# A change to a kernel

A Trainium2 kernel in raw Bass. Each change is traced through the code before it is run; then its result is given, and at the end why.

## The inputs

From the reference program:

~~~python
kernel_name = 'mk_perceiver_d4_seqx_r8_d1c990'
~~~

The reference program's inputs, by name, type and shape:

~~~text
x: float32 [1, 64, 256]
ctx_2048: float32 [1, 6272, 256]
mask_BxS2_ff1: float32 [1, 6272]
mask_BxSx4224_bf0: bool [1, 64, 528]
L0_xattn_Wq: float32 [256, 256]
L0_xattn_bq: float32 [256]
L0_xattn_Wk: float32 [256, 256]
L0_xattn_bk: float32 [256]
L0_xattn_Wv: float32 [256, 256]
L0_xattn_bv: float32 [256]
L0_xattn_Wqf: float32 [64, 16]
L0_xattn_Wkf: float32 [64, 16]
L0_xattn_Wo: float32 [256, 256]
L0_xattn_bo: float32 [256]
L0_attn_Wqkv: float32 [256, 768]
L0_attn_bqkv: float32 [768]
L0_attn_Wo: float32 [256, 256]
L0_attn_bo: float32 [256]
L0_ffn_router_weight: float32 [8, 256]
L0_ffn_sh_gate: float32 [1024, 256]
L0_ffn_sh_up: float32 [1024, 256]
L0_ffn_sh_down: float32 [256, 1024]
L0_ffn_r_gate: float32 [128, 256]
L0_ffn_r_up: float32 [128, 256]
L0_ffn_r_down: float32 [256, 128]
L1_xattn_Wq: float32 [256, 256]
L1_xattn_bq: float32 [256]
L1_xattn_Wkv: float32 [256, 512]
L1_xattn_bkv: float32 [512]
L1_xattn_Wp: float32 [256, 256]
L1_xattn_bp: float32 [256]
L1_attn_w_qkv: float32 [256, 768]
L1_attn_b_qkv: float32 [768]
L1_attn_w_out: float32 [256, 256]
L1_attn_b_out: float32 [256]
L1_ffn_gate_weight: float32 [8, 256]
L1_ffn_gate_lora_A: float32 [16, 256]
L1_ffn_gate_lora_B: float32 [8, 16]
L1_ffn_gate_up_proj: float32 [8, 256, 256]
L1_ffn_down_proj: float32 [8, 128, 256]
L1_ffn_gup_lora_A: float32 [8, 16, 256]
L1_ffn_gup_lora_B: float32 [8, 256, 16]
L1_ffn_down_lora_A: float32 [8, 16, 128]
L1_ffn_down_lora_B: float32 [8, 256, 16]
L2_xattn_ln_w: float32 [256]
L2_xattn_ln_b: float32 [256]
L2_xattn_wq: float32 [2048, 256]
L2_xattn_wq_scale: float32 []
L2_xattn_q_in_scale: float32 [256]
L2_xattn_wqx: float32 [2048, 256]
L2_xattn_wqx_scale: float32 []
L2_xattn_qx_in_scale: float32 [256]
L2_xattn_wk: float32 [1024, 256]
L2_xattn_wk_scale: float32 []
L2_xattn_k_in_scale: float32 [256]
L2_xattn_wv: float32 [1024, 256]
L2_xattn_wv_scale: float32 []
L2_xattn_v_in_scale: float32 [256]
L2_xattn_w_kv_x: float32 [2048, 256]
L2_xattn_qln_w: float32 [128]
L2_xattn_qln_b: float32 [128]
L2_xattn_kln_w: float32 [128]
L2_xattn_kln_b: float32 [128]
L2_xattn_qxln_w: float32 [128]
L2_xattn_qxln_b: float32 [128]
L2_xattn_kxln_w: float32 [128]
L2_xattn_kxln_b: float32 [128]
L2_xattn_wproj: float32 [256, 4096]
L2_xattn_proj_w_scale: float32 []
L2_xattn_proj_in_scale: float32 []
L2_xattn_proj_smooth: float32 [4096]
L2_attn_Wq: float32 [256, 256]
L2_attn_bq: float32 [256]
L2_attn_Wk: float32 [64, 256]
L2_attn_bk: float32 [64]
L2_attn_Wv: float32 [64, 256]
L2_attn_bv: float32 [64]
L2_attn_Wo: float32 [256, 256]
L2_attn_bo: float32 [256]
L2_ffn_ln1_w: float32 [256]
L2_ffn_ln2_w: float32 [256]
L2_ffn_Wq: float32 [256, 256]
L2_ffn_Wk: float32 [256, 256]
L2_ffn_Wv: float32 [256, 256]
L2_ffn_Wo: float32 [256, 256]
L2_ffn_A: float32 [256, 16]
L2_ffn_B: float32 [16, 1024]
L2_ffn_W_in_base: float32 [1024, 256]
L2_ffn_W_up_base: float32 [1024, 256]
L2_ffn_W_down: float32 [256, 1024]
L3_xattn_wq: float32 [256, 256]
L3_xattn_wk: float32 [256, 256]
L3_xattn_wv: float32 [256, 256]
L3_xattn_wo: float32 [256, 256]
L3_attn_Wq: float32 [256, 256]
L3_attn_bq: float32 [256]
L3_attn_Wk: float32 [256, 256]
L3_attn_bk: float32 [256]
L3_attn_Wv: float32 [256, 256]
L3_attn_bv: float32 [256]
L3_attn_convq_w: float32 [256, 1, 3]
L3_attn_convq_b: float32 [256]
L3_attn_convk_w: float32 [256, 1, 3]
L3_attn_convk_b: float32 [256]
L3_attn_ssm_kernel: float32 [256, 256]
L3_attn_D_skip: float32 [256]
L3_attn_Wo: float32 [256, 256]
L3_attn_bo: float32 [256]
L3_ffn_shared_w1: float32 [2, 256, 176]
L3_ffn_shared_b1: float32 [2, 176]
L3_ffn_shared_w2: float32 [2, 176, 256]
L3_ffn_shared_b2: float32 [2, 256]
L3_ffn_routed_w1: float32 [16, 256, 176]
L3_ffn_routed_b1: float32 [16, 176]
L3_ffn_routed_w2: float32 [16, 176, 256]
L3_ffn_routed_b2: float32 [16, 256]
L3_ffn_centroids: float32 [16, 256]
L3_ffn_bias: float32 [16]
~~~

## The kernel

This version passes the check below. Parts that the changes do not touch are left out, as marked.

~~~python
from contextlib import ExitStack
import numpy as np
import concourse.bass as bass
from concourse import mybir
ALU = mybir.AluOpType
ACT = mybir.ActivationFunctionType
AX = mybir.AxisListType.X
F32 = mybir.dt.float32
BF16 = mybir.dt.bfloat16
U32 = mybir.dt.uint32
T = 64
D = 256
KT = D // 128
SK = 6272
TILE = 128
NT = SK // TILE
SUB = 4
CHUNK = SUB * TILE
TWO = 2 * TILE
NC = -(-NT // SUB)
X3_PAIRS = NC // 2
SCORED = 12
PARTS = NT // SCORED
PROB_GROUPS = PARTS
LAST_IN = 2
X1_TILES = tuple(SCORED + (b == LAST_IN) for b in range(PARTS))
X1_FROM = tuple(TILE * sum(X1_TILES[:b]) for b in range(PARTS))
NH = 16
HD = 16
PAIRS = NH // 2
FD = 64
GROUPS = 8
GD = 128
NQ = 2 * GROUPS
# ... lines 35 to 40 left out
MAGIC = 12582912.0
# ... lines 42 to 47 stand in the diff
    return TILE * subs(c)
def span(c):
    return slice(CHUNK * c, CHUNK * c + width(c))
# ... lines 51 to 100 left out
def pack_piece(name, a):
    tr = lambda n: k_major(np.ascontiguousarray(a[n].T))
    cat = lambda *p: np.concatenate(p, 1)
    last = int(name[-1]) if name[-1].isdigit() else 0
    half = lambda n, i: k_major(np.ascontiguousarray(a[n][1024 * i:1024 * (i + 1)].T))
# ... lines 106 to 168 left out
    if name.startswith("f3_up"):
        _, first, end = F3_UP[last]
# ... lines 171 to 175 left out
    _, first, end = F3_DOWN[last]
# ... lines 177 to 262 left out
def perceiver(nc, io, first=0, last=11):
# ... lines 264 to 270 left out
    piece_from, at = {}, 0
    for s, n, w in PIECES:
        piece_from[n] = at
        at += w
    with ExitStack() as stack:
# ... lines 276 to 278 left out
        shared = {
# ... lines 280 to 309 left out
# ... lines 310 to 315 stand in the diff
        }
        shared_by = {name: by for by, signals in shared.items() for name, _, _ in signals}
        def sem(name):
            name = shared_by.get(name, name)
            if name not in sems:
                sems[name] = stack.enter_context(nc.semaphore(name))
            return sems[name]
        def since(name, n):
            for other, s, times in shared[shared_by[name]]:
                if other == name:
                    return n
                if runs(s):
                    n = n + times
# ... lines 329 to 332 left out
        ring = sb("ring", [128, NSLOT, SLOT])
# ... lines 334 to 344 left out
        S = sb("S", [128, SK])
# ... lines 346 to 349 left out
        x2_keys = sb("x2_keys", [128, 2, CHUNK])
        x2_probsT = sb("x2_probsT", [TILE, 2, 512])
        x2_q = sb("x2_q", [128, 128])
        ps = stack.enter_context(nc.psum_tensor("ps", [128, 8, 512], F32))
        psf = ps[:, :, :].rearrange("p b n -> p (b n)")
        def bank(b, n=512, p=128):
            return ps[0:p, b, 0:n]
# ... lines 357 to 365 left out
        def scratch(a, n, p=128):
            return S[0:p, a:a + n]
        def cut(ap, *dims):
            if len(dims) == 2:
                return ap.rearrange("p (a b) -> p a b", a=dims[0])
            return ap.rearrange("p (a b c) -> p a b c", a=dims[0], b=dims[1])
        def spread(ap, axis, n):
            shape = list(ap.shape)
            return ap.unsqueeze(axis).broadcast_to(shape[:axis] + [n] + shape[axis:])
# ... lines 375 to 381 left out
        def weights_here(eng, name):
            n = piece_no[name]
            if n in late:
                eng.wait_ge(sem("weights_late"), 16 * (late.index(n) + 1))
                return
            eng.wait_ge(sem(f"weights_in{n % NSLOT}"), 16 * (n // NSLOT + 1))
        weights_used = sem("weights_used")
        steps = {"dve": 0, "act": 0, "pool": 0}
        def link(eng, name, ins):
            steps[name] += 1
            ins.then_inc(sem(name + "_step"), 1)
            eng.wait_ge(sem(name + "_step"), steps[name])
        def busy(pe, n, b):
            product = C("ident").bitcast(BF16)
            moving = consts[:, 0:256].bitcast(BF16)
            for _ in range(n):
                pe.matmul(ps[:, b, :], product[:, 0:128], moving, start=True, stop=True)
        norms = [n for s in range(12) if runs(s) for n in {6: [6.5], 8: [8.5, 8]}.get(s, [s])]
# ... lines 400 to 405 stand in the diff
        def norm_scale(dve, n, out):
            dve.wait_ge(sem("rstd_ready"), norm_no[n] + 1)
            dve.tensor_scalar(out[:, :], x[:, :], moments[:, 0:1], rstd[:, 0:1], ALU.subtract, ALU.mult).then_inc(sem("norm_ready"), 1)
# ... lines 409 to 414 left out
        def norm_centred_vector(dve, n, meanwhile=None):
            norm_moments(dve)
            dve.tensor_scalar(xn[:, :], x[:, :], moments[:, 0:1], None, ALU.subtract).then_inc(sem("norm_ready"), 1)
# ... lines 418 to 425 left out
        def norm_pool(pool, n):
# ... lines 427 to 430 left out
# ... lines 431 to 442 stand in the diff
                ins = pe.transpose(ps[:, 7, k * T:(k + 1) * T], src[:, k * 128:(k + 1) * 128], C("ident")[0:T, 0:T])
            ins.then_inc(sem("normT_psum"), 1)
        def norm_scalar(act, n):
            act.wait_ge(sem("normT_psum"), transposed_no[n] + 1)
            act.copy(xnT[:, :, 0, :], cut(bank(7, KT * T), KT, T)).then_inc(sem("normT_ready"), 1)
        def normT_here(eng, n):
            eng.wait_ge(sem("normT_ready"), transposed_no[n] + 1)
# ... lines 450 to 452 left out
            pool.tensor_tensor(x[:, :], x[:, :], R(name), ALU.add).then_inc(sem("x_biased"), 1)
        def residual_vector(dve, s, product, ready):
            dve.wait_ge(*ready)
            if s in biased:
                dve.wait_ge(sem("x_biased"), biased.index(s) + 1)
            link(dve, "dve", dve.tensor_tensor(x[:, :], x[:, :], product, ALU.add))
# ... lines 459 to 465 stand in the diff
                ins = pe.transpose(ps[:, 7, n * T:(n + 1) * T], src[:, n * 128:(n + 1) * 128], C("ident")[0:T, 0:T])
            ins.then_inc(sem("attendedT_psum"), 1)
            project_out(pe, s, w, piece)
        def project_out(pe, s, w, piece=None):
            k = outs.index(s)
# ... lines 471 to 519 left out
        def mha_tensor(pe, s, n, meanwhile=None):
# ... lines 521 to 543 left out
            if masked:
                for c in range(2):
# ... lines 546 to 552 stand in the diff
                ins.then_inc(sem("mha_qkT_psum"), 1)
                busy(pe, BUSY_MHA[s][1], 4)
            for c in range(2):
                pe.wait_ge(sem("mha_keys_ready"), 2 * u + c + 1)
                for half in range(2):
                    part = keys[:, half, mha_part(g, c), :].rearrange("p h t -> p (h t)")
                    ins = pe.matmul(ps[rows_of(half), m_scores_bank[c], 0:g // 2 * T], m_qT[:, half, :], part, start=not masked, stop=True,
                                    skip_group_check=True)
                ins.then_inc(sem("mha_scores_psum"), 1)
# ... lines 562 to 568 stand in the diff
                    a = g // 2 * c + 2 * j
# ... lines 570 to 581 left out
            pe.wait_ge(sem("attended"), outs.index(s) + 1)
            pe.transpose(ps[:, 7, 0:128], m_attended, C("ident")).then_inc(sem("attendedT_psum"), 1)
            (project_dims if s == 8 else project_out)(pe, s, w[:, 1536:2048], MHA[s]["piece"])
        def mha_vector(dve, s):
# ... lines 586 to 626 left out
            else:
# ... lines 628 to 632 left out
                if m["rope"]:
                    link(dve, "dve", ins)
                    table, half = C(m["rope"][0]), m["rope"][1]
# ... lines 636 to 679 left out
        def self_attention(s, bias):
# ... lines 681 to 683 left out
            def dve_(dve):
# ... lines 685 to 695 left out
                residual_vector(dve, s, bank(6, D, T), (sem("projected"), outs.index(s) + 1))
# ... lines 697 to 705 stand in the diff
                mha_pool(pool, s)
# ... lines 707 to 738 left out
        def f0_tensor(pe):
# ... lines 740 to 762 left out
            busy(pe, 2, 4)
            pe.wait_ge(sem("f0_hT"), since("f0_hT", 1))
# ... lines 765 to 770 stand in the diff
        def silu_vector(dve, act, g, u, done):
            link(dve, "dve", dve.scalar_tensor_tensor(act, act, 1.0, g, ALU.add, ALU.mult))
            dve.scalar_tensor_tensor(act, act, 0.5, u, ALU.mult, ALU.mult).then_inc(done, 1)
        def f0_vector(dve):
            norm_vector(dve, 2)
            quantise(dve, 5, 6, 7)
            for part, (hidden, g, u) in enumerate(f0_parts):
# ... lines 778 to 784 left out
            dve.tensor_scalar(f0_exp, f0_l, f0_max, None, ALU.subtract).then_inc(sem("f0_shifted"), 1)
# ... lines 786 to 788 left out
            link(dve, "dve", dve.tensor_reduce(f0_sum, f0_exp, AX, ALU.add))
            link(dve, "dve", dve.reciprocal(f0_sum, f0_sum))
            link(dve, "dve", dve.tensor_scalar(f0_exp, f0_exp, f0_sum, None, ALU.mult))
            link(dve, "dve", dve.tensor_reduce(f0_weight, f0_exp, AX, ALU.add))
            dve.wait_ge(sem("f0_out_psum"), since("f0_out_psum", 1))
            for c in range(2):
                link(dve, "dve", dve.tensor_tensor(x[:, :], x[:, :], ps[rows_of(c), 6, 0:D], ALU.add))
# ... lines 796 to 801 stand in the diff
# ... lines 802 to 805 left out
            act.copy(f0_h, cut(bank(2), 4, 2 * T)).then_inc(sem("f0_hT"), 1)
            act.copy(f0_small_h, ps[:, 3, 0:T]).then_inc(sem("f0_small_hT"), 1)
# ... lines 808 to 828 left out
        def f1_tensor(pe):
# ... lines 830 to 879 left out
            up(0)
# ... lines 881 to 886 stand in the diff
# ... lines 887 to 892 left out
        def f1_vector(dve):
# ... lines 894 to 920 left out
            if runs(6):
                dve.wait_ge(sem("x2_first_in"), 16)
# ... lines 923 to 929 left out
# ... lines 930 to 935 stand in the diff
# ... lines 936 to 940 left out
            def copy(n):
                act.wait_ge(sem("f1_hT_psum"), since("f1_hT_psum", n + 1))
                act.copy(f1_h[:, 2 * n:2 * n + 2, :], cut(ps[:, 6 + n % 2, 0:2 * T], 2, T)).then_inc(sem("f1_hT"), 1)
# ... lines 944 to 962 left out
        def f2_tensor(pe):
            norm_tensor(pe, 8.5, xr)
            def meanwhile():
# ... lines 966 to 1169 left out
        def f3_tensor(pe):
# ... lines 1171 to 1202 left out
            def output(q):
                pe.wait_ge(sem("f3_hT"), since("f3_hT", q + 1))
                for j in f3_tiles(q):
                    name, first = [(name, first) for name, first, end in F3_DOWN if first <= j < end][0]
# ... lines 1207 to 1280 left out
            sp.dma_start(sw_ctxT[i], io["ctxT"][:, :, span(i)]).then_inc(sem(f"ctx_in{i}"), 16)
        def sweep_first_half(sp, half):
            tokens = slice(TWO * half, TWO * half + TWO)
            sp.dma_start(sw_ctxT[0][:, :, tokens], io["ctxT"][:, :, tokens]).then_inc(sem("ctx_first" if half == 0 else "ctx_in0"), 16)
# ... lines 1285 to 1288 left out
                    sp.dma_start(sw_ctxT[ph], io["ctxT"][:, :, ds((i * 2 + ph + 2) * CHUNK, CHUNK)]).then_inc(sem(f"ctx_in{ph}"), 16)
            sp.wait_ge(sem("sw_vk_psum"), SUB * (NC - 2))
            sp.dma_start(sw_ctxT[0][:, :, 0:width(NC - 1)], io["ctxT"][:, :, span(NC - 1)]).then_inc(sem("ctx_in0"), 16)
        def sweep_tensor(pe):
# ... lines 1293 to 1295 left out
                    pe.wait_ge(sem("ctx_first"), 16)
# ... lines 1297 to 1366 left out
            pe.wait_ge(sem("sw_zeros"), 1)
# ... lines 1368 to 1372 left out
            pe.wait_ge(sem("key_weights_in"), 16)
            keys_T(0, 0, 0, 2, 1)
            warm(2)
            pe.wait_ge(sem("vk_weights_in"), 16)
# ... lines 1377 to 1388 left out
            last = 2 * (NC - 1)
# ... lines 1390 to 1397 left out
            pe.wait_ge(sem("sw_sums_copied"), 1)
            for k in range(KT):
                ins = pe.transpose(ps[:, sw_keys_bank, 128 * k:128 * k + 128], sw_sums_copy[:, k, :], C("ident"))
            ins.then_inc(sem("sw_sumsT_psum"), 1)
        def sweep_scalar(act):
# ... lines 1403 to 1429 left out
            last = 2 * (NC - 1)
# ... lines 1431 to 1433 left out
            act.copy(sw_sums_copy, cut(bank(sw_sums_bank, 256), KT, 128)).then_inc(sem("sw_sums_copied"), 1)
            act.wait_ge(sem("sw_sumsT_psum"), 1)
            total = cut(bank(sw_keys_bank, 256), PAIRS, 32)
            for e in range(2):
                half = slice(T * e, T * e + T)
                act.copy(sweep_sums[half, :, HD * e:HD * e + HD], total[half, :, 0:HD]).then_inc(sem("sw_sums"), 1)
                act.copy(sweep_sums[half, :, 32 + e:33 + e], total[half, :, HD:HD + 1]).then_inc(sem("sw_sums"), 1)
        def sweep_vector(dve):
            dve.memset(bank(sw_sums_bank, 256), 0.0).then_inc(sem("sw_sums_zeros"), 1)
            dve.wait_ge(sem("kv1_in"), 16)
            dve.wait_ge(sem("sw_zeros"), 1)
            dve.wait_ge(sem("mask_in"), 16)
            key = cut(sw_key, NH, HD)
# ... lines 1447 to 1498 left out
            for i in range(NC // 2):
                four_pairs(i)
                if i == 0:
# ... lines 1502 to 1507 stand in the diff
# ... lines 1508 to 1511 left out
        def quantise(dve, *parts):
            for part in parts:
# ... lines 1514 to 1516 left out
                dve.tensor_tensor(cut(value_int16[part % 2][:, 0:(b - a) * D], b - a, D), vals[0:TILE, a:b, :],
                                  spread(value_inv, 1, b - a), ALU.mult).then_inc(sem("values_rounded"), 1)
# ... lines 1519 to 1524 left out
        def sweep_pool(pool):
            pool.memset(sw_value_absmax, 0.0).then_inc(sem("sw_zeros"), 1)
# ... lines 1527 to 1533 left out
# ... lines 1534 to 1542 stand in the diff
            for o in range(KT):
                for k in range(KT):
# ... lines 1545 to 1557 stand in the diff
                ins = pe.matmul(ps[0:T, 2, 34 * j:34 * j + 34], x0_features[:, j, :], sweep_sums[:, j, :], start=True, stop=True)
            ins.then_inc(sem("x0_sums_psum"), 1)
            out_tensor(pe, 0, attended, w[:, 1024:1536], "x0")
        def x0_vector(dve):
# ... lines 1562 to 1573 left out
            residual_vector(dve, 0, bank(6, D, T), (sem("projected"), outs.index(0) + 1))
        def x0_scalar(act):
# ... lines 1576 to 1579 left out
                   .then_inc(sem("x0_qT"), 1)
# ... lines 1581 to 1587 stand in the diff
            pool.partition_all_reduce(value_step[:, :], sw_value_absmax, 128, bass.bass_isa.ReduceOp.max).then_inc(sem("value_max"), 1)
# ... lines 1589 to 1592 left out
        keys_room = x2_keys[:, :, :].rearrange("p a n -> p (a n)")
# ... lines 1594 to 1612 left out
        def x1_probsT(j, e):
            a, n = X1_FROM[e], TILE * X1_TILES[e]
            if e == 0:
                place = x1_scores_of[j % 2][:, a + n // 2:a + n]
            elif e == LAST_IN:
                place = keys_room[:, 0:n // 2]
            else:
                place = wide_flat[:, 768 * (e // 2):768 * (e // 2) + n // 2]
# ... lines 1621 to 1631 left out
        def x1_last_pieces(e):
            last = [(6, 384, 1536, 128)] if e == LAST_IN else []
            return [(3 * (e - 2) + q, 0, 512 * q, 512) for q in range(3)] + last
        def x1_last_place(e, a, n):
            place = x1_probsT(PAIRS - 1, e).rearrange("p s q -> p (s q)").bitcast(mybir.dt.int16)
            return place[:, a:a + n]
        def x1_tensor(pe):
# ... lines 1639 to 1641 left out
            w = W("x1")
# ... lines 1643 to 1649 stand in the diff
                    a = 512 * i + 128 * j
                    ins = pe.transpose(ps[:, X1_TURNED[i], j * T:(j + 1) * T], x1_q_rows[:, a:a + 128], C("ident")[0:T, 0:T])
                ins.then_inc(sem("x1_qT_psum"), 1)
            busy(pe, 3, 3)
            def scores(j, b):
                m = PARTS * j + b
# ... lines 1656 to 1671 left out
                ins.then_inc(sem("x1_scores_psum"), 1)
# ... lines 1673 to 1682 left out
            def weigh(j, e):
                pe.wait_ge(*x1_turned(j, e))
                if e == 0:
                    if j + 1 < PAIRS:
                        pe.wait_ge(sem("x1_scores"), since("x1_scores", PARTS * (j + 1) + LAST_IN + 1))
# ... lines 1688 to 1692 left out
                                    start=e == 0 and s == 0, stop=e == PROB_GROUPS - 1 and s == n - 1)
# ... lines 1694 to 1699 stand in the diff
            pe.wait_ge(sem("values_narrowed"), 9)
            for j in range(PAIRS):
                if j == PAIRS - 1:
                    pe.wait_ge(sem("x1_scores"), since("x1_scores", PARTS * PAIRS))
# ... lines 1704 to 1728 left out
        def x1_vector(dve):
# ... lines 1730 to 1749 left out
                dve.wait_ge(sem("x1_scores_psum"), since("x1_scores_psum", PARTS * j + b + 1))
# ... lines 1751 to 1777 left out
            def copy_last(e, i):
# ... lines 1779 to 1781 left out
                dve.wait_ge(sem("x1_last_psum"), since("x1_last_psum", 4 * (e - 2) + i + 1))
# ... lines 1783 to 1788 stand in the diff
                if j + 1 < PAIRS:
                    for b in range(PARTS):
# ... lines 1791 to 1806 left out
            ins.then_inc(sem("attended"), 1)
# ... lines 1808 to 1814 stand in the diff
                a, n = X1_FROM[e], TILE * X1_TILES[e]
# ... lines 1816 to 1837 left out
        x2_dev = wide
# ... lines 1839 to 1841 left out
        x2_max, x2_sum, x2_small = sb("x2_max", [128, NC + 1]), sb("x2_sum", [128, NC + 1]), sb("x2_small", [128, 4])
# ... lines 1843 to 1865 left out
        x2_wk_mean = x2_small[:, 1:3]
        x2_var, x2_inv = cut(x2_max[:, 0:2 * SUB], 2, SUB), cut(x2_sum[:, 0:2 * SUB], 2, SUB)
        x2_dev_flat = x2_dev[:, :, :].rearrange("p a n -> p (a n)")
        x2_inv_smooth = x2_dev_flat[:, 1024:1024 + 2 * NQ]
# ... lines 1870 to 1875 stand in the diff
        ctxT = keysT[:, :, TILE:]
        ctx_and_ones = vals_room[0:TILE, :].rearrange("p (n d) -> p n d", n=NT)
# ... lines 1878 to 1884 stand in the diff
            dve.tensor_scalar(x2_wk_mean, x2_wk_mean, 1.0 / GD, None, ALU.mult).then_inc(sem("x2_wk_sum"), 1)
            dve.wait_ge(sem("x2_wk_sum"), g * 2 + 2)
            dve.tensor_tensor(x2_wk, of_group, spread(x2_wk_mean, 2, GD), ALU.subtract).then_inc(sem("x2_wk_ready"), 1)
        def x2_key_bank(g, c):
            return 4 + c if isinstance(g, int) and g == 0 and c < 2 else c % 3
        def x2_tensor(pe):
            def keys(g, c, parts=range(KT)):
                if c == 0:
                    pe.wait_ge(sem("x2_wk_ready"), g + 1)
                    if not (isinstance(g, int) and g == 0):
                        pe.wait_ge(sem("x2_squared"), g * NC)
                elif c >= 3:
                    pe.wait_ge(sem("x2_squared"), g * NC + (c - 2))
# ... lines 1898 to 1901 left out
                        ins.then_inc(sem("x2_keys_psum"), 1)
            pe.wait_ge(sem("ctxT_in"), 16 * KT)
# ... lines 1904 to 1909 left out
            def block(i):
                name, which, _ = x2_blocks[i]
# ... lines 1912 to 1954 left out
            def variance(g, c):
                pe.wait_ge(sem("x2_square_low"), g * NC + (c + 1))
                if c >= 1 or not (isinstance(g, int) and g == 0):
                    pe.wait_ge(sem("x2_var_read"), g * NC + c)
                for s in range(subs(c)):
# ... lines 1960 to 1962 left out
# ... lines 1963 to 1969 stand in the diff
                    pe.wait_ge(sem("x2_scores"), since("x2_scores", g * NC + (c - 1)))
                elif not (isinstance(g, int) and g == 0):
# ... lines 1972 to 1978 left out
                ins.then_inc(sem("x2_scores_psum"), 1)
# ... lines 1980 to 2019 left out
            def change(scored, weighed, ahead):
# ... lines 2021 to 2036 left out
                if scored is None:
                    project(2, 4)
                if weighed is not None:
                    values(weighed)
            def step(scored, weighed, ahead, between={}):
                for c in range(NC):
# ... lines 2043 to 2049 stand in the diff
                            scores(scored, c + 1)
# ... lines 2051 to 2081 left out
        def x2_vector(dve):
# ... lines 2083 to 2100 left out
            key_weights = lambda g, before=None: x2_key_weights(dve, g, before)
# ... lines 2102 to 2133 left out
                dve.wait_ge(sem("x2_squared"), g * NC + (c + 1))
# ... lines 2135 to 2149 left out
                dve.wait_ge(sem("x2_scores_psum"), since("x2_scores_psum", g * NC + (c + 1)))
# ... lines 2151 to 2203 left out
                    dve.wait_ge(sem("x2_scores_psum"), since("x2_scores_psum", scored * NC + NC))
# ... lines 2205 to 2295 left out
            dve.wait_ge(sem("x2_cross_done"), GROUPS)
            round_heads(2 * NQ - 2, 2 * NQ)
            dve.wait_ge(sem("x2_out_psum"), since("x2_out_psum", 1))
            for c in range(2):
                link(dve, "dve", dve.scalar_tensor_tensor(x[:, :], ps[rows_of(c), 0, 0:D], x2_small[0:T, 0:1], x[:, :], ALU.mult, ALU.add))
        def round_vector(dve, wide, narrow, power, out):
# ... lines 2302 to 2305 left out
            link(dve, "dve", dve.tensor_tensor(out, narrow, wide, ALU.add))
# ... lines 2307 to 2313 stand in the diff
                    act.wait_ge(sem("x2_scores_psum"), since("x2_scores_psum", g * NC))
                act.copy(x2_keys[:, c % 2, 0:width(c)], ps[:, x2_key_bank(g, c), 0:width(c)]).then_inc(sem("x2_keys_ready"), 1)
            def square(g, c):
                if c >= 2:
# ... lines 2318 to 2324 stand in the diff
            src = cut(bank(7, KT * T), KT, T)
# ... lines 2326 to 2378 left out
            act.copy(x2_mean, C("mean128")[:, 0:1]).then_inc(sem("x2_mean_ready"), 1)
            def change(scored, weighed, ahead):
# ... lines 2381 to 2385 left out
                if weighed is not None:
                    copy_mix(weighed)
                if scored is not None:
                    exp(scored, 0)
                if weighed is not None:
                    copy_cross(weighed)
                if scored is not None:
# ... lines 2393 to 2403 stand in the diff
            normalise(1)
# ... lines 2405 to 2410 stand in the diff
# ... lines 2411 to 2415 left out
            with act.Fori(1, GROUPS - 2) as g:
                g = act.snap(g, max_val=GROUPS - 3)
# ... lines 2418 to 2468 left out
            pe.wait_ge(sem("ctxT_in"), 16 * KT)
# ... lines 2470 to 2604 left out
        def reload_ctxT(sp):
            for k in range(KT):
                if runs(3):
                    sp.wait_ge(sem("x1_scores_psum"), since("x1_scores_psum", PARTS * (PAIRS // KT) * (k + 1)))
                sp.dma_start(ctxT[:, k, :], io["ctxT"][:, k, :]).then_inc(sem("ctxT_in"), 16)
        def reload_ctxN(sp):
            if runs(3):
                sp.wait_ge(sem("attended"), outs.index(3) + 1)
            sp.dma_start(ctxN, io["ctxN"]).then_inc(sem("ctxN_in"), 16)
        block = stack.enter_context(nc.Block())
        @block.sync
        def _(sp):
            n_first = min(len(pieces), NSLOT)
            def load(n):
# ... lines 2619 to 2637 stand in the diff
                        load_late(k)
            def load_late(n):
                _, name, w = pieces[n]
                a = piece_from[name]
                sp.dma_start(W(name), io["weights"][:, a:a + w]).then_inc(sem("weights_late"), 16)
            if sweep:
                a, n_keys = piece_from["pre"], KT * D
                sp.dma_start(W("pre")[:, 0:n_keys], io["weights"][:, a:a + n_keys]).then_inc(sem("key_weights_in"), 16)
                SWEEP_LOADS[2](sp, 0)
                both, from_both = cut(W("pre")[:, n_keys:], KT, 3 * D), cut(io["weights"][:, a + n_keys:a + pieces[0][2]], KT, 3 * D)
                sp.dma_start(both[:, :, 0:2 * D], from_both[:, :, 0:2 * D]).then_inc(sem("vk_weights_in"), 16)
            kv1, kv1_end = row_bias_at["kv1"][0], sum(row_bias_at["kv1"])
            sp.dma_start(row_biases[:, kv1:kv1_end], io["row_biases"][:, kv1:kv1_end]).then_inc(sem("kv1_in"), 16)
            if sweep:
                sp.dma_start(both[:, :, 2 * D:], from_both[:, :, 2 * D:]).then_inc(sem("weights_in0"), 16)
                sp.wait_ge(sem("ctx_first"), 16)
# ... lines 2654 to 2656 left out
                sp.dma_start(consts[:, :], io["constants"]).then_inc(sem("constants_in"), 16)
                SWEEP_LOADS[0](sp, 1)
            sp.dma_start(x[:, :], io["x"]).then_inc(sem("x_in"), 16)
            for a, b in ((0, kv1), (kv1_end, n_row_biases)):
                sp.dma_start(row_biases[:, a:b], io["row_biases"][:, a:b]).then_inc(sem("params_in"), 16)
            if not runs(5) and (runs(6) or runs(9)):
                reload_ctxT(sp)
                reload_ctxN(sp)
# ... lines 2665 to 2670 stand in the diff
                if n in late:
# ... lines 2672 to 2676 left out
                load(n)
            sp.wait_ge(sem("latent_done"), 1)
            sp.dma_start(io["out"], x[:, :]).then_inc(sem("stored"), 16)
            sp.wait_ge(sem("stored"), 16)
        @block.tensor
        def _(pe):
# ... lines 2683 to 2690 left out
        def _(dve):
# ... lines 2692 to 2703 left out
        def _(act):
# ... lines 2705 to 2719 left out
        def _(pool):
# ... lines 2721 to 2727 left out
def kernel(**inputs):
# ... lines 2729 to 2732 left out
    io = {n: nc.dram_tensor(n, v.shape, F32, kind="ExternalInput").ap() for n, v in arrays.items()}
    io["out"] = nc.dram_tensor("out", (T, D), F32, kind="ExternalOutput").ap()
# ... lines 2735 to 2737 left out
~~~

## The check

Each version is built for the chip and then run in the instruction-level simulator with its race detector on. The run must end, and the outputs must be finite and agree with the reference within bounds. A version can fail by a data race, a semaphore race, a deadlock, NaN or inf, wrong values, a read of memory that it has not written, or a refusal by the build. The simulator fills memory that was never written with NaN and refuses most reads of bytes that still belong to an earlier tile.

## Change 1, to the kernel above

~~~diff
--- before.py
+++ after.py
@@ -42,6 +42,13 @@
 LN255 = float(np.log(255.0))
 SLOT = 2048
 NSLOT = 4
+KEPT = ((1, 3), (GROUPS - 1, 3), (1, 5), (GROUPS - 1, 5), (1, 7), (GROUPS - 1, 7), (1, 9), (GROUPS - 1, 9), (1, 11))
+KEPT_GROUPS = (1, GROUPS - 1)
+KEPT_LOADS = ((0, 3), (1, 5), (0, 7), (1, 9), (1, 9))
+KEPT_LOAD_OF = (0, 0, 1, 1, 2, 2, 3, 4, None)
+KEPT_LOAD_DONE = (0, 0, 2, 4, 7)
+KEPT_BANK = (4, 5, 4, 5, 5, 3, 6, 1, 6)
+KEPT_AT = (2432, 2944, 2432, 2944, 2432, 2944, 4800, 3968, 4608)
 def subs(c):
     return min(SUB, NT - SUB * c)
 def width(c):
@@ -310,6 +317,15 @@
             "low_psum": (("f1_low_psum", 5, 1), ("f1_lows_psum", 5, 1), ("f2_low_psum", 8, 1)),
             "narrowT_psum": (("f1_down_lowT_psum", 5, 1),),
             "narrowT_ready": (("f1_down_lowT_ready", 5, 1),),
+            "key_weights": (("key_weights_in", 0, 16), ("kept_weights_in", 0, 32)),
+            "zeros": (("sw_zeros", 0, 1), ("kept_weights", 0, 1)),
+            "x2_loads": (("x2_first_in", 6, 16), ("x2_kept_in", 6, 16 * len(KEPT))),
+            "first_ctx": (("ctx_first", 0, 16), ("kept_ctx0", 0, 32)),
+            "vk_weights": (("vk_weights_in", 0, 16), ("kept_ctx1", 0, 48)),
+            "sums_turned": (("sw_sumsT_psum", 0, 1), ("kept_psum", 0, len(KEPT))),
+            "sums_copied": (("sw_sums_copied", 0, 1), ("kept_copied", 0, len(KEPT))),
+            "kv1_and_kept": (("kv1_in", 0, 16), ("kept_stored0", 0, 80)),
+            "mask_and_kept": (("mask_in", 0, 16), ("kept_stored1", 0, 64)),
             "x2_heads_psum": (("x2_const_psum", 6, 2), ("x2_core_psum", 6, 1), ("x2_coreT_psum", 6, 1), ("x2_core_out_psum", 6, 1)),
             "x2_heads_step": (("x2_const_ready", 6, 2), ("x2_v_ready", 6, 1), ("x2_core_exp", 6, 1), ("x2_coreT", 6, 1),
                               ("x2_core_done", 6, 1)),
@@ -400,6 +416,66 @@
         norm_no = {n: k for k, n in enumerate(norms)}
         transposed = [n for n in norms if n != 8]
         transposed_no = {n: k for k, n in enumerate(transposed)}
+        kept_units = KEPT if first == 0 and last >= 6 else ()
+        kept_order = sorted(range(len(kept_units)), key=lambda u: kept_units[u])
+        kept_keys = nc.dram_tensor("kept_keys", (len(KEPT), 128, CHUNK), F32).ap()
+        kept_weights = ring[:, 2, SLOT - 512:SLOT].rearrange("p (g k n) -> p g k n", g=2, k=KT)
+        kept_weights_flat = cut(ring[:, 2, SLOT - 512:SLOT], 4, GD)
+        kept_ctx = [cut(x2_keys[:, :, :].rearrange("p a n -> p (a n)"), KT, CHUNK),
+                    cut(x2_probsT[:, :, :].rearrange("p a n -> p (a n)"), KT, CHUNK)]
+        kept_pieces = [0]
+        def kept_load_no(i):
+            return sum(1 for place, _ in KEPT_LOADS[:i + 1] if place == KEPT_LOADS[i][0])
+        def keep(pe, n):
+            for piece in range(kept_pieces[0], kept_pieces[0] + n):
+                u, (half, k) = piece // 4, divmod(piece % 4, KT)
+                g, c = kept_units[u]
+                load = KEPT_LOAD_OF[u]
+                if piece % 4 == 0:
+                    if u == 0:
+                        pe.wait_ge(sem("kept_weights"), since("kept_weights", 1))
+                    if u >= 2:
+                        pe.wait_ge(sem("kept_copied"), since("kept_copied", u))
+                    if load is None:
+                        pe.wait_ge(sem("ctxT_in"), 16 * KT)
+                    else:
+                        pe.wait_ge(sem(f"kept_ctx{KEPT_LOADS[load][0]}"), since(f"kept_ctx{KEPT_LOADS[load][0]}", 16 * kept_load_no(load)))
+                a = TWO * half
+                if load is None:
+                    source = ctxT[:, k, CHUNK * c + a:CHUNK * c + a + TWO]
+                else:
+                    source = kept_ctx[KEPT_LOADS[load][0]][:, k, a:a + TWO]
+                ins = pe.matmul(ps[:, KEPT_BANK[u], a:a + TWO], kept_weights[:, KEPT_GROUPS.index(g), k, :], source,
+                                start=k == 0, stop=k == KT - 1)
+                if piece % 4 == 3:
+                    ins.then_inc(sem("kept_psum"), 1)
+            kept_pieces[0] += n
+        def copy_kept(act, u):
+            if kept_units:
+                act.wait_ge(sem("kept_psum"), since("kept_psum", u + 1))
+                if u >= 2:
+                    act.wait_ge(sem(f"kept_stored{u % 2}"), since(f"kept_stored{u % 2}", 16 * (u // 2)))
+                act.copy(scratch(KEPT_AT[u], CHUNK), bank(KEPT_BANK[u])).then_inc(sem("kept_copied"), 1)
+        def store_kept(sp, u):
+            if kept_units:
+                sp.wait_ge(sem("kept_copied"), since("kept_copied", u + 1))
+                sp.dma_start(kept_keys[u], scratch(KEPT_AT[u], CHUNK)).then_inc(sem(f"kept_stored{u % 2}"), 16)
+        def kept_stored(eng, units):
+            for s in range(2):
+                n = len([u for u in range(units) if u % 2 == s])
+                eng.wait_ge(sem(f"kept_stored{s}"), since(f"kept_stored{s}", 16 * n))
+        def load_kept_ctx(sp, i):
+            if kept_units:
+                place, c = KEPT_LOADS[i]
+                if i >= 2:
+                    sp.wait_ge(sem("kept_psum"), since("kept_psum", KEPT_LOAD_DONE[i]))
+                sp.dma_start(kept_ctx[place], io["ctxT"][:, :, span(c)]).then_inc(sem(f"kept_ctx{place}"), 16)
+        def centre_kept_weights(dve):
+            mean = x2_small[:, 0:4]
+            dve.wait_ge(sem("kept_weights_in"), since("kept_weights_in", 16 * len(KEPT_GROUPS)))
+            link(dve, "dve", dve.tensor_reduce(mean, kept_weights_flat, AX, ALU.add))
+            link(dve, "dve", dve.tensor_scalar(mean, mean, 1.0 / GD, None, ALU.mult))
+            dve.tensor_tensor(kept_weights_flat, kept_weights_flat, spread(mean, 2, GD), ALU.subtract).then_inc(sem("kept_weights"), 1)
         def norm_moments(dve):
             link(dve, "dve", dve.bn_stats(stats[:, :], x[:, :]))
             link(dve, "dve", dve.bn_aggr(moments[:, :], stats[:, :]))
@@ -431,12 +507,15 @@
             pool.tensor_tensor(rstd[:, :], var_eps[:, :], C("neg_half")[0:T, :], ALU.pow).then_inc(sem("rstd_ready"), 1)
         BUSY_NORM = {1: (9, 4), 2: (9, 4), 3: (8, 3), 4: (6, 3), 5: (8, 4), 6.5: (0, 3), 7: (8, 4), 8.5: (9, 4), 9: (9, 3),
                      10: (4, 1), 11: (4, 5)}
-        BUSY_OUT = {0: (8, 3), 1: (2, 5), 3: (3, 5), 4: (2, 5), 7: (2, 5), 9: (2, 5)}
+        KEPT_NORM = {1: 4, 2: 4, 3: 4, 4: 3, 5: 4} if kept_units else {}
+        BUSY_OUT = {0: (8, 3), 1: (2, 4), 3: (3, 5), 4: (2, 5), 7: (2, 5), 9: (2, 5)}
         BUSY_MHA = {1: (3, 4, 4), 4: (7, 4, 4), 7: (7, 5, 6), 8: (0, 0, 4)}
         def norm_tensor(pe, n, src=xn):
             if transposed_no[n] == 0:
                 pe.wait_ge(sem("constants_in"), 16)
-            if n in BUSY_NORM:
+            if n in KEPT_NORM:
+                keep(pe, KEPT_NORM[n])
+            elif n in BUSY_NORM:
                 busy(pe, *BUSY_NORM[n])
             pe.wait_ge(sem("norm_ready"), norm_no[n] + 1)
             for k in range(KT):
@@ -459,7 +538,9 @@
         outs = [s for s in (0, 1, 3, 4, 7, 8, 9) if runs(s)]
         def out_tensor(pe, s, src, w, piece=None):
             k = outs.index(s)
-            if s in BUSY_OUT:
+            if s == 0 and kept_units:
+                keep(pe, 4)
+            elif s in BUSY_OUT:
                 busy(pe, *BUSY_OUT[s])
             pe.wait_ge(sem("attended"), k + 1)
             for n in range(KT):
@@ -546,7 +627,11 @@
                     pe.matmul(bank(m_scores_bank[c], g // 2 * T), whole(C("ident")), spread(whole(C("tri_neg")), 1, g // 2),
                               start=True, stop=False, skip_group_check=True)
             if s in mha_by_rows:
-                busy(pe, BUSY_MHA[s][0], 4)
+                if s == 4 and kept_units:
+                    keep(pe, 1)
+                    busy(pe, BUSY_MHA[s][0] - 2, 4)
+                else:
+                    busy(pe, BUSY_MHA[s][0], 4)
                 pe.wait_ge(sem("mha_qk_ready"), mha_by_rows.index(s) + 1)
                 for k in range(KT):
                     ins = pe.transpose(ps[:, 2, 128 * k:128 * k + 128], m_qkv[:, 128 * k:128 * k + 128], C("ident"))
@@ -562,7 +647,9 @@
             if meanwhile:
                 meanwhile()
             for c in range(2):
-                if not meanwhile:
+                if s == 1 and kept_units:
+                    keep(pe, 2)
+                elif not meanwhile:
                     busy(pe, BUSY_MHA[s][2], 4)
                 pe.wait_ge(sem("mha_exp_ready"), 2 * u + c + 1)
                 for j in range(g // 4):
@@ -697,9 +784,13 @@
             def act_(act):
                 norm_scalar(act, s)
                 if s == 1:
+                    copy_kept(act, 2)
                     narrow_values(act, 3)
+                if s == 4:
+                    copy_kept(act, 7)
                 mha_scalar(act, s)
                 if s == 1:
+                    copy_kept(act, 3)
                     narrow_values(act, 4)
             def pool_(pool):
                 norm_pool(pool, s)
@@ -765,6 +856,8 @@
             weights_here(pe, "f0_down")
             split_down(pe, 6, f0_h, W("f0_down"))
             pe.wait_ge(sem("f0_small_hT"), 1)
+            if kept_units:
+                pe.wait_ge(sem("kept_copied"), since("kept_copied", 5))
             pe.matmul(bank(5, D, T), f0_small_h, w[:, 512:768], start=True, stop=True).then_inc(sem("f0_out_psum"), 1)
             pe.wait_ge(sem("f0_out_psum"), since("f0_out_psum", 1))
             pe.sem_inc(weights_used, 2)
@@ -796,6 +889,7 @@
             link(dve, "dve", dve.scalar_tensor_tensor(x[:, :], bank(5, D, T), f0_weight, x[:, :], ALU.mult, ALU.add))
         def f0_scalar(act):
             norm_scalar(act, 2)
+            copy_kept(act, 4)
             narrow_values(act, 5)
             act.wait_ge(sem("f0_part_psum"), 1)
             act.activation(f0_act, bank(0), ACT.Tanh, scale=0.5).then_inc(sem("f0_tanh"), 1)
@@ -881,6 +975,8 @@
             up(1)
             up(2)
             up(3)
+            if kept_units:
+                pe.wait_ge(sem("kept_copied"), since("kept_copied", 9))
             turn(0)
             for n in range(1, 4):
                 turn(n)
@@ -930,6 +1026,7 @@
             link(dve, "dve", dve.tensor_tensor(x[:, :], x[:, :], ps[rows_of(1), 0, 0:D], ALU.add))
         def f1_scalar(act):
             norm_scalar(act, 5)
+            copy_kept(act, 8)
             act.wait_ge(sem("f1_shifted"), since("f1_shifted", 1))
             act.activation(f1_p, f1_p, ACT.Exp).then_inc(sem("f1_router_exp"), 1)
             def tanh(n):
@@ -1502,6 +1599,8 @@
                     dve.wait_ge(sem("x_in"), 16)
                     if runs(0):
                         norm_vector(dve, 0)
+                if i == 1 and kept_units:
+                    centre_kept_weights(dve)
             pair_step(2 * (NC - 1), 0, subs(NC - 1))
             largest(NC - 1, subs(NC - 1))
         def value_steps(dve):
@@ -1534,9 +1633,14 @@
         x0_part = scratch(640, D, T).rearrange("p (j e d) -> p j e d", e=2, d=HD)
         x0_den = cut(scratch(896, NH, T), PAIRS, 2)
         def x0_tensor(pe):
-            busy(pe, 2, 3)
+            def while_waiting():
+                if kept_units:
+                    keep(pe, 1)
+                else:
+                    busy(pe, 2, 3)
+            while_waiting()
             norm_tensor(pe, 0)
-            busy(pe, 2, 3)
+            while_waiting()
             normT_here(pe, 0)
             weights_here(pe, "x0")
             w = W("x0")
@@ -1545,13 +1649,13 @@
                     ins = pe.matmul(ps[:, 0, o * T:(o + 1) * T], w[:, 256 * k + 128 * o:256 * k + 128 * o + 128], xnT[:, k, 0, :],
                                     start=k == 0, stop=k == KT - 1)
             ins.then_inc(sem("x0_qT_psum"), 1)
-            busy(pe, 2, 3)
+            while_waiting()
             pe.wait_ge(sem("x0_qT"), 2)
             for j in range(PAIRS):
                 ins = pe.matmul(ps[:, 1, j * T:(j + 1) * T], w[:, 512 + 128 * (j % 4):640 + 128 * (j % 4)], x0_qT[:, j // 4, :],
                                 start=True, stop=True)
             ins.then_inc(sem("x0_features_psum"), 1)
-            busy(pe, 2, 3)
+            while_waiting()
             pe.wait_ge(sem("x0_features"), 1)
             pe.wait_ge(sem("sw_sums"), 4)
             for j in range(PAIRS):
@@ -1581,7 +1685,9 @@
             act.wait_ge(sem("x0_features_psum"), 1)
             act.activation(x0_features, cut(bank(1), PAIRS, T), ACT.Relu).then_inc(sem("x0_features"), 1)
             narrow_values(act, 0, 1)
+            copy_kept(act, 0)
             out_scalar(act, 0)
+            copy_kept(act, 1)
             narrow_values(act, 2)
         def x0_pool(pool):
             pool.wait_ge(sem("sw_value_max"), 2 * NC)
@@ -1643,7 +1749,10 @@
             for k in range(KT):
                 ins = pe.matmul(bank(0, D, T), xnT[:, k, 0, :], w[:, D * k:D * k + D], start=k == 0, stop=k == KT - 1)
             ins.then_inc(sem("x1_q_psum"), 1)
-            busy(pe, 9, 3)
+            if kept_units:
+                keep(pe, 4)
+            else:
+                busy(pe, 9, 3)
             for i in range(2):
                 pe.wait_ge(sem("x1_q_ready"), since("x1_q_ready", i + 1))
                 for j in range(4):
@@ -1694,6 +1803,8 @@
                 ins.then_inc(sem("x1_weighed"), 1)
             scores(0, 0)
             scores(0, 1)
+            if kept_units:
+                pe.wait_ge(sem("kept_copied"), since("kept_copied", 7))
             for p, b in ((0, 2), (0, 3), (1, 0), (1, 1)):
                 busy(pe, 4, 6)
                 scores(p, b)
@@ -1783,6 +1894,10 @@
                 dve.tensor_scalar(x1_last_place(e, a, n), ps[:, b, at:at + n], 2.0 ** 24, None, ALU.mult)\
                    .then_inc(x1_turned(PAIRS - 1, e)[0], 4 if e == LAST_IN else 8)
             for b in range(PARTS):
+                if b == 1 and kept_units:
+                    kept_stored(dve, 6)
+                if b == PARTS - 1 and kept_units:
+                    kept_stored(dve, 7)
                 score(0, b)
             exp_bias(0)
             for j in range(PAIRS):
@@ -1808,7 +1923,9 @@
             residual_vector(dve, 3, bank(6, D, T), (sem("projected"), outs.index(3) + 1))
         def x1_scalar(act):
             norm_scalar(act, 3)
+            copy_kept(act, 5)
             narrow_values(act, 8)
+            copy_kept(act, 6)
             def exp(j, e):
                 if e == 0:
                     act.wait_ge(sem("x1_bias_ready"), since("x1_bias_ready", j + 1))
@@ -1870,6 +1987,18 @@
         x2_narrow, x2_power = x2_keys[:, 0, :].bitcast(BF16), x2_keys[:, 1, :].bitcast(BF16)
         x2_rounded = (0, NQ, 2 * NQ - 2)
         x2_mean = sw_value_part[:, 0:1].bitcast(BF16)[:, 0:1]
+        def kept(g, c):
+            return isinstance(g, int) and (g, c) in kept_units
+        def not_made(g, c):
+            if isinstance(g, int):
+                return len([u for u in kept_units if u <= (g, c)])
+            return len([u for u in kept_units if u[0] == 1])
+        def kept_here(eng, g, c):
+            eng.wait_ge(sem("x2_kept_in"), since("x2_kept_in", 16 * not_made(g, c)))
+        def load_kept(sp, u):
+            g, c = kept_units[u]
+            sp.wait_ge(sem("x2_scores_psum"), since("x2_scores_psum", g * NC + (c - 1)))
+            sp.dma_start(x2_keys[:, c % 2, :], kept_keys[u]).then_inc(sem("x2_kept_in"), 16)
         def high_half(c):
             return x2_dev[:, c % 2, 0:width(c)].bitcast(BF16).rearrange("p (n h) -> p n h", h=2)[:, :, 1]
         x2_low = [sw_key_both[:, i, :].bitcast(BF16) for i in range(2)]
@@ -1878,7 +2007,7 @@
         ctxN = ctx_and_ones[:, :, 0:D]
         def x2_key_weights(dve, g, before=None):
             if before is not None:
-                dve.wait_ge(sem("x2_keys_psum"), before * NC + NC)
+                dve.wait_ge(sem("x2_keys_psum"), before * NC + (NC - not_made(before, NC - 1)))
             of_group = x2_wk if isinstance(g, int) and g == 0 else cut(W("x2_kx"), KT, 1024)[:, :, ds(g * GD, GD)]
             dve.tensor_reduce(x2_wk_mean, of_group, AX, ALU.add).then_inc(sem("x2_wk_sum"), 1)
             dve.wait_ge(sem("x2_wk_sum"), g * 2 + 1)
@@ -1963,7 +2092,10 @@
                     ins = pe.matmul(ps[:, 7, a:a + 1], x2_low[c % 2][:, tile_of], x2_mean, start=False, stop=True)
                 ins.then_inc(sem("x2_keys_var"), 1)
             def scores(g, c):
-                pe.wait_ge(sem("x2_keys_ready"), g * NC + (c + 1))
+                if kept(g, c):
+                    kept_here(pe, g, c)
+                else:
+                    pe.wait_ge(sem("x2_keys_ready"), g * NC + (c + 1 - not_made(g, c)))
                 if c == 0:
                     pe.wait_ge(sem("x2_tile_ready"), since("x2_tile_ready", g * 2 + 2))
                 if c >= 2:
@@ -2043,7 +2175,7 @@
                     if weighed is not None:
                         weigh(weighed, c)
                     if scored is not None:
-                        if c + 3 < NC:
+                        if c + 3 < NC and not kept(scored, c + 3):
                             keys(scored, c + 3)
                         if c + 1 < NC:
                             variance(scored, c + 1)
@@ -2307,7 +2439,7 @@
             return dve.tensor_tensor(out, out, wide, ALU.subtract)
         def x2_scalar(act):
             def copy_keys(g, c):
-                act.wait_ge(sem("x2_keys_psum"), g * NC + (c + 1))
+                act.wait_ge(sem("x2_keys_psum"), g * NC + (c + 1 - not_made(g, c)))
                 if c >= 2:
                     act.wait_ge(sem("x2_scores_psum"), since("x2_scores_psum", g * NC + (c - 1)))
                 elif c == 0 and not (isinstance(g, int) and g == 0):
@@ -2318,7 +2450,12 @@
                     act.wait_ge(sem("x2_keys_var"), g * NC + (c - 1))
                 elif not (isinstance(g, int) and g == 0):
                     act.wait_ge(sem("x2_keys_var"), g * NC)
-                act.activation(x2_dev[:, c % 2, 0:width(c)], ps[:, x2_key_bank(g, c), 0:width(c)], ACT.Square).then_inc(sem("x2_squared"), 1)
+                if kept(g, c):
+                    kept_here(act, g, c)
+                    source = x2_keys[:, c % 2, 0:width(c)]
+                else:
+                    source = ps[:, x2_key_bank(g, c), 0:width(c)]
+                act.activation(x2_dev[:, c % 2, 0:width(c)], source, ACT.Square).then_inc(sem("x2_squared"), 1)
             copy_keys(0, 0)
             square(0, 0)
             act.wait_ge(sem("normT_psum"), transposed_no[6.5] + 1)
@@ -2393,11 +2530,14 @@
                     exp(scored, 1)
             def step(scored, weighed, ahead, between={}):
                 for c in range(NC):
-                    if scored is not None and c + 2 < NC:
+                    ahead_kept = scored is not None and c + 2 < NC and kept(scored, c + 2)
+                    if scored is not None and c + 2 < NC and not ahead_kept:
                         copy_keys(scored, c + 2)
                         square(scored, c + 2)
                     if weighed is not None and c + 2 < NC:
                         exp(weighed, c + 2)
+                    if ahead_kept:
+                        square(scored, c + 2)
                     if c in between:
                         between[c]()
                 change(scored, weighed, ahead)
@@ -2405,6 +2545,8 @@
             take_heads(0)
             normalise(2)
             take_heads(1)
+            if kept_units:
+                kept_stored(act, len(kept_units))
             copy_const(0)
             take_heads(2)
             copy_const(1)
@@ -2619,19 +2761,42 @@
                 _, name, w = pieces[n]
                 a = piece_from[name]
                 sp.dma_start(W(name), io["weights"][:, a:a + w]).then_inc(sem(f"weights_in{n % NSLOT}"), 16)
+                if name == "f0_up":
+                    store_kept(sp, 0)
+                    load_kept_ctx(sp, 2)
+                    store_kept(sp, 1)
+                if name == "f0_routed":
+                    store_kept(sp, 2)
+                    load_kept_ctx(sp, 3)
+                    store_kept(sp, 3)
+                if name == "f0_down":
+                    store_kept(sp, 4)
                 if name == "f1_lora":
+                    store_kept(sp, 5)
+                    store_kept(sp, 6)
                     if runs(3):
                         sp.wait_ge(sem("values_narrowed"), 9)
                         for j in range(PAIRS):
                             for e in range(PROB_GROUPS):
                                 if j < PAIRS - 1 or e not in X1_BY_TENSOR:
                                     x1_turn(sp, j, e)
+                    if kept_units:
+                        sp.wait_ge(sem("x1_scores_psum"), since("x1_scores_psum", PARTS * PAIRS))
+                    load_kept_ctx(sp, 4)
                     reload_ctxT(sp)
+                if name == "f1_experts0":
+                    store_kept(sp, 7)
                 if name == "f1_experts3" and runs(6):
                     first = piece_from["x2_kx"]
                     sp.dma_start(x2_wk, cut(io["weights"][:, first:first + KT * 1024], KT, 1024)[:, :, 0:GD]).then_inc(sem("x2_first_in"), 16)
+                    store_kept(sp, 8)
                 if name == "x2_vx":
                     reload_ctxN(sp)
+                if name == "x2_proj1" and kept_units:
+                    kept_stored(sp, len(kept_units))
+                    sp.wait_ge(sem("x2_first_in"), 16)
+                    for u in kept_order:
+                        load_kept(sp, u)
                 if late and name == "f3_up1":
                     sp.wait_ge(sem("x3_scores_psum"), since("x3_scores_psum", X3_PAIRS + 1))
                     for k in late:
@@ -2665,6 +2830,15 @@
             for n in range(2 if sweep else 0, n_first):
                 load(n)
             sp.dma_start(filter_sb[:, :], io["filterT"]).then_inc(sem("params_in"), 16)
+            if kept_units:
+                sp.wait_ge(sem("key_weights_in"), 16)
+                sp.wait_ge(sem("vk_weights_in"), 16)
+                first_key = piece_from["x2_kx"]
+                for i, g in enumerate(KEPT_GROUPS):
+                    of_group = cut(io["weights"][:, first_key:first_key + KT * 1024], KT, 1024)[:, :, g * GD:g * GD + GD]
+                    sp.dma_start(kept_weights[:, i, :, :], of_group).then_inc(sem("kept_weights_in"), 16)
+                for i in range(2):
+                    load_kept_ctx(sp, i)
             if sweep:
                 SWEEP_LOADS[1](sp)
             for n in range(n_first, len(pieces)):
~~~

### Trace

1. The diff, hunk by hunk.
- Constants: nine units (g, c), their banks, scratch offsets and context loads.
- `shared`: eleven kept or renamed signals share semaphores.
- Helpers: `keep` (PE matmul into `KEPT_BANK[u]`), `copy_kept` (Activation, PSUM to S), `store_kept` (S to DRAM `kept_keys`), `load_kept_ctx` (into `x2_keys`/`x2_probsT`), `centre_kept_weights` (ring slot 2 tail, `x2_small`).
- `norm_tensor`, `out_tensor`, `mha_tensor`, `x0_tensor`, `x1_tensor`: `busy` replaced by `keep`; `BUSY_OUT[1]` moves from bank 5 to bank 4.
- self-attention, f0, f1, x0, x1 on Activation: nine `copy_kept` calls. PE gains waits on `kept_copied` at 5, 7 and 9.
- x1 DVE: waits for stores before scores overwrite S.
- x2: kept chunks skip `keys` and `copy_keys`, are loaded into `x2_keys`, and counts are lowered by `not_made`.
- SP: stores, context loads, weight loads and kept loads.

2. Do the pieces add up to nine units? x0 calls `while_waiting()` four times, giving 4 pieces (u0). `out_tensor` 0 gives 4 (u1), norm 1 gives 4 (u2), and mha 1 gives 2+2 (u3). Norm 2 is u4, norm 3 is u5, and x1 is u6. Norm 4 gives 3 and mha 4 gives 1 (u7). Norm 5 is u8. The total is 36 = 9·4.

3. Shared counts. `kept_ctx0` receives loads 0 and 2 = 32. `kept_ctx1` receives loads 1, 3 and 4 = 48. Even stores are 0, 2, 4, 6, 8 = 80 and odd stores are 64. All match the table. Could a kept increment meet an old wait? SP waits `key_weights_in` 16, `vk_weights_in` 16 and `ctx_first` 16 before the kept DMAs. `kv1_in` and `mask_in` are waited on by DVE before `centre_kept_weights`, which leads through PE and Activation to the first store. The chain closes these.

4. Context buffers. Load 2 overwrites place 0 after `kept_psum` 2 (u0, u1 done). Load 3 overwrites place 1 after 4. Load 4 waits for 7 and for all x1 scores. Each wait uses a full multiple of 16, and the previous load on that semaphore has been consumed, which is what the Trainium skill's DMA page asks for when DMAs share a semaphore.

5. Centring. `kept_weights_flat` is [128,4,128], `mean` is [128,4], and `spread(mean, 2, GD)` gives [128,4,128]. The two loads are awaited at 16+32 = 48. The widths of pieces in ring slot 2 are left out, so whether the tail stays free is not judged.

6. Scratch in x1. u5 is at 2944 to 3456 and part 1 begins at 1536. `kept_stored(dve, 6)` precedes part 1. u6 is at 4800 to 5312 and part 3 begins at 128·37 = 4736, with `kept_stored(dve, 7)` before it. Part 0 ends at 1536, below 2432. These close. Scratch maps of the other stages are left out.

7. x2 counts. NC = 13. Group 1 makes 13−5 = 8 key chunks, so after it `x2_keys_psum` is 21, equal to 13+(13−5). For (1,4), the wait is 13+5−1 = 17, and copies 0, 1, 2, 4 after group 0 give 17. A register g uses 5, right for the middle groups. For group 7, chunk 3, four of the odd chunks are dropped one by one on top of five.

8. Kept loads into `x2_keys[:, 1, :]`. Load (1,5) waits for `x2_scores_psum` 13+4, that is, scores(1,3) finished. Could `square(1,3)` still be reading the slot? PE issues `variance(1,3)` before `scores(1,3)`, and variance waits for `x2_square_low`, which is derived from the square. Scores(1,3) also waited for load (1,3), so two loads never share the count in flight.

9. PSUM by unit. PE's own guard in `keep` is `pe.wait_ge(sem("kept_copied"), since("kept_copied", u))` for u ≥ 2: all earlier units are copied before a new one.
- u0 (bank 4) and u1 (bank 5): both copies precede `norm_scalar(act, 1)`, and ScalarE is FIFO, so `normT_ready` for norm 1 covers them.
- u4 (bank 5): f0 waits for 5 before `bank(5, D, T)`.
- u5 (bank 3): u6 waits for 6 copies before any x1 score.
- u6 (bank 6): wait for 7 before `busy(pe, 4, 6)`.
- u7 (bank 1): copied before `mha_scalar`, so `mha_exp_ready` covers later stages.
- u8 (bank 6): wait for 9 before `turn(0)`.

10. u2 remains. `KEPT_NORM[1]` = 4 writes bank 4 during norm 1. Activation reads it in `act_`: `norm_scalar(act, s)`, then `copy_kept(act, 2)`. PE goes on through `normT_here` and the projections, then, if s = 1 is in `mha_by_rows`, reaches the retained branch `busy(pe, BUSY_MHA[s][0], 4)` with `BUSY_MHA[1] = (3, 4, 4)`. That would be three matmuls of 512 columns into bank 4 with `start=True`, and four more would follow with `busy(pe, BUSY_MHA[s][1], 4)`. Only the third entry became `keep(pe, 2)`.

11. Does something order those writes after the copy? The `normT_ready` increment comes from the Activation instruction before `copy_kept(act, 2)`, so it proves nothing about the copy. The first busy stands before the `mha_qk_ready` wait. The copy's increment is `kept_copied` 3 above the base, and the next PE wait for it is in u3's first `keep`, after both busy calls. The copy itself may be held back by `kept_stored0` at 16, a DMA to DRAM, while PE does not wait for that DMA. Lines 521 to 543 are unchanged, so they cannot name `kept_copied`; whether they contain some other Activation handshake is not visible. The membership of `mha_by_rows` is also left out, so whether s = 1 takes this branch is not visible.

12. Consequence. PE writing bank 4 while ScalarE reads all 128 partitions of it is the pair the Trainium skill's PSUM page names as a collision, and it says the chip does not arbitrate. If the busy matmul lands first, the stored (1,5) keys are also replaced by identity products.

13. Was bank 5 handled? `BUSY_OUT[1]` moved to bank 4 to spare u3 in bank 5, whose copy comes after `mha_scalar`. By that stage u2 has been copied, because u3 waited for it. The move therefore fixes u3 only.

14. SP order. Store 0 and load 2 hang off the f0_up load. Of the context loads, the wait for `kept_psum` 2 needs only load 0, already issued. Store 1 follows, and `copy_kept(3)` can pass. Kept loads for groups 1 and 7 block later pieces. The piece list is left out; no cycle shows in the printed lines.

15. Weighing. Counts, kept loads and x1 scratch close. The one unclosed access is bank 4 in stage 1: the Activation copy of u2 against the busy matmuls of `mha_tensor`, with no wait between them in print. It comes early in the run, before any output could differ. The forecast is a data race, with the hidden by-rows list and ring-slot widths as the remaining doubt.

Verdict before the run: it fails with a data race (chance of passing: 36 in 100).

### Result

The version failed with a data race.

~~~text
PsumBankConflict: PSUM bank conflict (core 0): PE WRITE(ps) and the earlier DVE READ(ps) both use PSUM bank 6, partitions 0-31, and nothing orders them: the earlier instruction is DVE instruction #666 and engine PE is only synchronized with DVE instructions through #665.
Prior Instruction I-5429 : DVE TensorTensor wait:S[x_biased]>=4 out=[dt.float32@x_sb_set:[[256, 64], [1, 256]]] in=[dt.float32@x_sb_set:[[256, 64], [1, 256]], dt.float32@ps_set+3072:[[4096, 64], [1, 256]]] op=AluOpType.add  update:S[dve_step]++1
Current Instruction I-1951 :  PE Matmult wait:S[ctxT_in]>=32 out=[dt.float32@ps_set+3072:[[4096, 128], [1, 256]]] in=[dt.float32@keysT_set+5760:[[12800, 128], [1, 256]], dt.float32@ring_set+5632:[[8192, 128], [1, 128]]] start_tensor_calc=True stop_tensor_calc=False tile_size=(128, 128) tile_position=(0, 0) 
~~~

## Trying a fix

The PE write goes to ps+3072, bank 6, from keysT+5760 = 128 + 512·11 with `ctxT_in` at 32: it is u8, (1, 11), the first piece of `keep` in norm 5. The DVE read, #666 with `x_biased` >= 4, is stage 4's `residual_vector` on `bank(6, D, T)`. `norm_tensor` runs `keep` before its `norm_ready` wait, so PE knows DVE only through #665. The entry `5: 4` in `KEPT_NORM` set this off; the replaced `busy` wrote bank 4. A repair that keeps u8 in bank 6 must place it after that read. `norm_ready` for norm 5 is raised later by DVE, from the updated x, so u8 belongs behind it. Moving u8 to bank 4 would depend on f1 lines left out. Units u2, u4, u5 and u7, also before `norm_ready`, use other banks.

~~~diff
--- before.py
+++ after.py
@@ -508,5 +508,5 @@
         BUSY_NORM = {1: (9, 4), 2: (9, 4), 3: (8, 3), 4: (6, 3), 5: (8, 4), 6.5: (0, 3), 7: (8, 4), 8.5: (9, 4), 9: (9, 3),
                      10: (4, 1), 11: (4, 5)}
-        KEPT_NORM = {1: 4, 2: 4, 3: 4, 4: 3, 5: 4} if kept_units else {}
+        KEPT_NORM = {1: 4, 2: 4, 3: 4, 4: 3} if kept_units else {}
         BUSY_OUT = {0: (8, 3), 1: (2, 4), 3: (3, 5), 4: (2, 5), 7: (2, 5), 9: (2, 5)}
         BUSY_MHA = {1: (3, 4, 4), 4: (7, 4, 4), 7: (7, 5, 6), 8: (0, 0, 4)}
@@ -522,4 +522,6 @@
                 ins = pe.transpose(ps[:, 7, k * T:(k + 1) * T], src[:, k * 128:(k + 1) * 128], C("ident")[0:T, 0:T])
             ins.then_inc(sem("normT_psum"), 1)
+            if n == 5 and kept_units:
+                keep(pe, 4)
         def norm_scalar(act, n):
             act.wait_ge(sem("normT_psum"), transposed_no[n] + 1)
~~~

PE now waits for norm 5's `norm_ready`, hence for the residual read, before u8 touches bank 6. The transposes precede `keep`, so ScalarE can pass `norm_scalar` to `copy_kept(act, 8)`. The total stays 36 pieces, and the wait for 9 copies before `turn(0)` stays. The restored `busy` writes bank 4 as in the passing kernel. The remaining risk lies later: u8's scratch range, the ring tail in f1 and the x2 kept loads have not yet been exercised. Chance of passing: 66 in 100.

The patched version passed the check.

The run confirms that u8 behind `norm_ready` is ordered after stage 4's read of bank 6, and that the later uses which the forecast left open pass the check; it was not run on a chip. The patch cures the fault. It gives up the overlap of u8 with norm 5's DVE work and adds `busy(8, 4)` back. Another place to mend is u8's entry in `KEPT_BANK`, with bank users in f1 that are left out.

## Why change 1 failed

The rule that decides the case is in the Trainium skill's PSUM page: two engines on one bank and quadrant at the same time collide without arbitration, so a writer must be ordered after the last reader of the bank. Before the change, this place held `busy` with `5: (8, 4)`, in another bank than the residual. A chip could return wrong residual data or raise the collision error (not run).

The trace in hindsight. The forecast was right, but by a wrong cause: bank 4 in stage 1 instead of unit 8 in bank 6.
Step 9 is false where it closes "u8 (bank 6): wait for 9 before `turn(0)`": that guards later writers, while stage 4's `residual_vector` may still read bank 6 when `keep` starts.
Step 15 is false in "The one unclosed access is bank 4": bank 6 was open.
Step 1 miscounts "eleven kept or renamed signals": the diff adds nine shared entries; the slip does not bear on the failure.
The lines cited in steps 10 and 11 stand unchanged in the patched version, which the check accepts; the printed lines do not show whether s = 1 takes the by-rows branch. Those steps rested on left-out lines 521 to 543 and on `mha_by_rows`. The ring-tail and piece-list doubts are also settled for the simulator by the passing run.

To carry over. When a change gives an engine's accesses another PSUM bank, check that they are ordered against every other engine's access to the same bank and quadrant, earlier as well as later. Ahead of a stage's first wait, the earlier ones include the previous stage's last reads.
